# A change to a kernel

A Trainium2 kernel in raw Bass. Each change is traced through the code before it is run; then its result is given, and at the end why.

## The inputs

From the reference program:

~~~python
kernel_name = 'mk_flamingo_gated_d2_seqx_r8_aa52e5'
~~~

The reference program's inputs, by name, type and shape:

~~~text
x: float32 [32, 128, 128]
ctx_1024: float32 [32, 77, 128]
mask_BxSxS2_ik1: int32 [32, 128, 77]
mask_BxS2_bf0: bool [32, 77]
g_xattn: float32 [2]
g_ffn: float32 [2]
L0_xattn_Wq: float32 [128, 128]
L0_xattn_bq: float32 [128]
L0_xattn_Wk: float32 [128, 128]
L0_xattn_bk: float32 [128]
L0_xattn_Wv: float32 [128, 128]
L0_xattn_bv: float32 [128]
L0_xattn_ln_gamma: float32 [128]
L0_xattn_ln_beta: float32 [128]
L0_ffn_up: float32 [8, 256, 128]
L0_ffn_gate: float32 [8, 256, 128]
L0_ffn_down: float32 [8, 128, 256]
L0_ffn_router: float32 [8, 128]
L0_ffn_w_up_s: float32 [256, 128]
L0_ffn_w_gate_s: float32 [256, 128]
L0_ffn_w_down_s: float32 [128, 256]
L1_xattn_Wq: float32 [128, 128]
L1_xattn_bq: float32 [128]
L1_xattn_Wk: float32 [128, 128]
L1_xattn_bk: float32 [128]
L1_xattn_Wv: float32 [128, 128]
L1_xattn_bv: float32 [128]
L1_xattn_Wo: float32 [128, 128]
L1_xattn_bo: float32 [128]
L1_xattn_logit_scale: float32 [16]
L1_xattn_bias_table: float32 [257, 16]
L1_ffn_tile_sigs: float32 [8, 128]
L1_ffn_W: float32 [8, 128, 128]
L1_ffn_b: float32 [8, 128]
~~~

## The kernel

This version passes the check below. Parts that the changes do not touch are left out, as marked.

~~~python
from contextlib import ExitStack
import concourse.bass as bass
import numpy as np
from concourse import mybir
F32 = mybir.dt.float32
BF16 = mybir.dt.bfloat16
I32 = mybir.dt.int32
U32 = mybir.dt.uint32
U8 = mybir.dt.uint8
ALU = mybir.AluOpType
ACT = mybir.ActivationFunctionType
AX = mybir.AxisListType
# ... lines 13 to 15 left out
SK = 77
# ... lines 17 to 32 left out
PAIR = 2
NG = B // PAIR
QB = 8
NQ = B // QB
# ... lines 37 to 47 left out
ACT_SHARED = {("norm2", 0): (0, 4), ("xTs", 0): (4, 5), ("qs", 0): (5, 6), ("xTs", 1): (6, 7), ("pe0", 2): (7, 8)}
# ... lines 49 to 64 left out
C_FIRST = C_SEG + E * (QB + 1)
# ... lines 66 to 70 left out
def constants():
# ... lines 72 to 77 left out
    c[:, C_SEG:C_FIRST] = np.arange(E * (QB + 1)) % (QB + 1) != 0
# ... lines 79 to 99 left out
def wait(eng, sem, value):
    if isinstance(value, int) and value <= 0:
        return
    eng.wait_ge(sem, value)
# ... lines 104 to 118 left out
def written_out(n, stages):
    first = min(lag for _, lag in stages)
    for turn in range(n + max(lag for _, lag in stages) - first):
        for stage, lag in stages:
            item = turn - (lag - first)
            if 0 <= item < n:
                stage(item)
# ... lines 126 to 137 left out
def build(nc, a, out):
    with ExitStack() as ctx:
# ... lines 140 to 210 left out
        QH = [sb(f"QH{u}", [128, E, QB + 1]) for u in range(2)]
        upto = [sb(f"upto{u}", [128, E, QB + 1]) for u in range(2)]
# ... lines 213 to 224 left out
def everything(nc, sb, sem, sems, bank, a, out, m):
# ... lines 226 to 229 left out
    with nc.Block() as block:
# ... lines 231 to 241 left out
        def _(pe):
            h["pe_program"](pe)
            f["pe_program"](pe, h["s"]["wh"])
# ... lines 245 to 289 left out
def attend_0(nc, sb, sem, sems, bank, a, m, f, units):
# ... lines 291 to 308 left out
    xT = [halves(units["hT"][0][u], 0) for u in two]
    sm = [sb(f"sm{u}", [128, PAIR, SK]) for u in two]
# ... lines 311 to 324 left out
    best = sb("best", [128, QB])
    cand = sb("cand", [128, QB, E])
    where = sb("where", [128, E, QB])
    slotf = sb("slotf", [128, QB])
# ... lines 329 to 332 left out
    logit = bLG[:, 0:QB * E].rearrange("p (b e) -> p b e", b=QB)
    place = lambda q: (bLG if q == NQ - 1 else bMK if q == NQ - 2 else bSC)[:, 2 * S:2 * S + E * QB].rearrange("p (e b) -> p e b", e=E)
    s = sems("a", "w0 cen pe0 act0 stat var rs q xT xTs v v0 v1 mkr mk mb sc sm mx ex pT pTs u umv "
                  "iv inv z zg xmv inv1 xn1 xT2 xT2s lg sh cum rk wh slot")
# ... lines 337 to 341 left out
    spread = lambda t: t.rearrange("p (o d) -> p o d", o=1).to_broadcast([128, PAIR, D])
    late = [
        (m["padRi"][:, :], a["pad"].rearrange("(o n) -> o n", o=1).to_broadcast([128, B * SK])),
        (sorted_x[E * REGION:E * REGION + 512], a["spare"][E:E + 4].rearrange("t p d -> (t p) d")),
        (sorted_x[E * REGION + 512:E * REGION + DUMPS * 128], a["spare"][E:E + DUMPS - 4].rearrange("t p d -> (t p) d")),
        *[(m["wgu"][:, 2 * k:2 * k + 2, :], a["wgu"][:, 2 * k:2 * k + 2, :]) for k in range(E // 2)],
        *[(m["wdn"][:, 4 * k:4 * k + 4, :], a["wdn"][:, 4 * k:4 * k + 4, :]) for k in range(E // 4)],
        (m["w2"][:, :, :], a["w2"]), (m["b2"][:, :], a["b2"]),
    ]
    n_late = len(late)
    def sp_program(sp):
        def rows(k):
            sp.dma_start(X[:, PIECES[k]:PIECES[k + 1], :],
                         a["x"][PIECES[k]:PIECES[k + 1]].rearrange("b s d -> s b d")).then_inc(s_x[k], 16)
        def load(g):
            wait(sp, s["mkr"], g - 5)
            wait(sp, s["v"], g - 5)
            sp.dma_start(ctxT[g % 6][:, :], a["ctxT"][:, g, :]).then_inc(l_ctx[g % 6], 16)
            wait(sp, s["mb"], g - 2)
            sp.dma_start(mask[g % 3][:, :, :], a["mask"][:, pair(g), :]).then_inc(l_mask[g % 3], 16)
        rows(0)
        load(0)
        rows(1)
        load(1)
        rows(2)
        load(2)
        rows(3)
        load(3)
        rows(4)
        load(4)
        load(5)
        rows(5)
        load(6)
        sp.dma_start(m["wc"][:, :], a["wc"]).then_inc(m["s_wc"], 16)
        load(7)
        sp.dma_start(m["wide_qk"], bass.AP(tensor=a["table"].tensor, offset=128,
                                           ap=[[a["table"].shape[1], NH], [-1, 128], [1, SK]])).then_inc(m["s_window"], 16)
        for g in range(8, NG):
            load(g)
            sp.dma_start(*late[g - 8]).then_inc(s_late, 16)
        for dst, src in late[NG - 8:]:
            sp.dma_start(dst, src).then_inc(s_late, 16)
        sp.wait_ge(m["s_window"], 16)
        sp.dma_start(m["biasQ"][:, :, :], m["wide_qk"].rearrange("h q k -> q h k")).then_inc(m["s_bias"], 16)
    def pe_program(pe):
        pe.wait_ge(m["s_wa"], 16)
        nc.tensor.matmul(bMK[:, D + 1:D + 2], wkT, cols[:, 0:1], start=True, stop=True)
        pe.wait_ge(s["cen"], 2)
        nc.tensor.matmul(bMK[:, D + 2:D + 3], bv1B[:, :], cols[:, 1:2], start=True, stop=True)
        pe.wait_ge(s["cen"], 5)
        nc.tensor.matmul(bMK[:, 0:D], wkT, wqT, start=True, stop=True)
        nc.tensor.matmul(bMK[:, D:D + 1], wqT, cols[:, 1:2], start=True, stop=True).then_inc(s["pe0"], 1)
        pe.wait_ge(m["s_id"], 16)
        pe.wait_ge(s["act0"], 4)
        def rows_T(g):
            if g == 0 or piece_of(g) != piece_of(g - 1):
                pe.wait_ge(s_x[piece_of(g)], 16)
            wait(pe, s["xTs"], g)
            for b in range(PAIR):
                last = nc.tensor.transpose(bXT[:, b * 128:b * 128 + 128], X[:, PAIR * g + b, :], ident)
            last.then_inc(s["xT"], 1)
        def values(g):
            if g == 0:
                pe.wait_ge(m["s_wb"], 16)
            wait(pe, s["v1"], g)
            for b in range(PAIR):
                last = nc.tensor.matmul(bV[0:SK, b * 2 * D:(b + 1) * 2 * D], ctxT[g % 6][:, b * SK:(b + 1) * SK],
                                        wv01, start=True, stop=True)
            last.then_inc(s["v"], 1)
        def keys(g):
            pe.wait_ge(l_ctx[g % 6], 16 * (g // 6 + 1))
            wait(pe, s["mk"], g)
            nc.tensor.matmul(bMK[:, 0:PK], wqk[:, :], ctxT[g % 6][:, :], start=True, stop=True)
            if g == 0:
                pe.wait_ge(m["s_wb"], 16)
                pe.wait_ge(s["w0"], 2)
            nc.tensor.matmul(bMK[:, PK:2 * PK], wk1, ctxT[g % 6][:, :], start=True, stop=True)
            nc.tensor.matmul(BIAS, uqB[:, :], ctxT[g % 6][:, :], start=True, stop=False)
            pe.wait_ge(s["mb"], g + 1)
            nc.tensor.matmul(BIAS, identb[:, :], mb[g % 2][:, :, :].rearrange("p b k -> p (b k)"),
# ... lines 422 to 428 stand in the diff
                last = nc.tensor.matmul(bSC[:, b * SK:(b + 1) * SK], xT[g % 2][:, b, :], M[g % 2][:, b * SK:(b + 1) * SK],
                                        start=True, stop=True)
            last.then_inc(s["sc"], 1)
        def probs_T(g):
            pe.wait_ge(s["ex"], g + 1)
            wait(pe, s["pTs"], g)
            for b in range(PAIR):
                last = nc.tensor.transpose(bPT[0:SK, b * 128:b * 128 + 128], P[g % 2][:, b, :], ident)
            last.then_inc(s["pT"], 1)
        def weigh(g):
            pe.wait_ge(s["pTs"], g + 1)
            pe.wait_ge(s["v0"], g + 1)
            wait(pe, s["z"], g - 1)
            for b in range(PAIR):
                last = nc.tensor.matmul(U[g % 2][:, b, :], PT[g % 2][:, b, :], V0[g % 2][:, b, :], start=True, stop=True)
            last.then_inc(s["u"], 1)
# ... lines 445 to 451 stand in the diff
        def ranked(q):
            pe.wait_ge(s["cum"], q + 1)
            nc.tensor.matmul(place(q), ones[:, :], upto[q % 2][:, :, 1:QB + 1], start=True, stop=False)
            nc.tensor.matmul(place(q), tri, QH[q % 2][:, :, 1:QB + 1], start=False, stop=True).then_inc(s["rk"], 1)
# ... lines 456 to 462 stand in the diff
        def logits(g):
            q, i = divmod(g, QB // PAIR)
            pe.wait_ge(s["xT2s"], g + 1)
            for b in range(PAIR):
                last = nc.tensor.matmul(logit[:, PAIR * i + b, :], XNT[:, PAIR * g + b, :], router, start=True, stop=True)
            last.then_inc(s["lg"], 1)
        def unit(j):
            if j < EARLY:
                if j == 0:
                    pe.wait_ge(m["s_wc"], 16)
                    pe.wait_ge(s["sm"], NG)
                units["gate_up"](pe, j, 0)
                if j == 0:
                    pe.wait_ge(s["v1"], NG)
                units["gate_up"](pe, j, 1)
            if 0 < j <= EARLY:
                if j == 1:
                    pe.wait_ge(s["pTs"], NG)
                    pe.wait_ge(f["s_gate"], 1)
                units["down"](pe, j - 1)
        def warm(n):
            pe.wait_ge(s["v1"], NG)
            for k in range(n):
                nc.tensor.matmul(bV[:, 0:3 * PK], identb[:, :], mb[0][:, :, :].rearrange("p (o b) k -> p o (b k)", o=1)
                                 .to_broadcast([128, 3, PK]), start=True, stop=True)
        def before(table):
            def stage(g):
# ... lines 490 to 497 stand in the diff
        ranked(NQ - 1)
    def act_program(act):
        for dst, src, done in ((m["wa"][:, :], a["wa"], m["s_wa"]), (ident, a["cst"][:, C_IDENT:C_TRI], m["s_id"]),
                               (m["wb"][:, :], a["wb"], m["s_wb"]),
                               (m["rows"][:, :], a["rows"].rearrange("(o n) -> o n", o=1).to_broadcast([128, WR]), m["s_rows"]),
                               (cst[:, C_TRI:C_END], a["cst"][:, C_TRI:C_END], m["s_cst"])):
            act.dma_start(dst, src).then_inc(done, 16)
        act.wait_ge(s["pe0"], 1)
        nc.scalar.activation(uq[:, :], bMK[:, D + 1:D + 2], ACT.Copy).then_inc(s["act0"], 1)
        nc.scalar.activation(c0[:, :], bMK[:, D + 2:D + 3], ACT.Copy, scale=D ** -0.5).then_inc(s["act0"], 1)
        nc.scalar.activation(wqk[:, :], bMK[:, 0:D], ACT.Copy).then_inc(s["act0"], 1)
        nc.scalar.activation(m0[:, :], bMK[:, D:D + 1], ACT.Copy).then_inc(s["act0"], 1)
        act.wait_ge(m["s_rows"], 16)
        nc.scalar.activation(tg[:, :], gates, ACT.Tanh).then_inc(s["act0"], 1)
        nc.scalar.activation(qscale[:, :], cols[:, 4:5], ACT.Exp).then_inc(s["act0"], 1)
        def rows_T(g):
            act.wait_ge(s["xT"], g + 1)
            wait(act, s["sc"], g - 1)
            nc.scalar.activation(xT[g % 2][:, :, :].rearrange("p b s -> p (b s)"), bXT[:, 0:PAIR * S], ACT.Copy).then_inc(s["xTs"], 1)
        def keys(g):
            act.wait_ge(s["mkr"], g + 1)
            wait(act, s["sm"], g - 1)
            nc.scalar.activation(M[g % 2][:, :], bMK[:, 0:PK], ACT.Identity, bias=m0[:, 0:1])
            nc.scalar.activation(K1T[:, pair(g), :], bMK[:, PK:2 * PK].rearrange("p (b k) -> p b k", b=PAIR),
                                 ACT.Identity, bias=cols[:, 3:4])
            nc.scalar.activation(bias[g % 2][:, :, :].rearrange("p b k -> p (b k)"), BIAS, ACT.Identity,
                                 bias=c0[:, 0:1]).then_inc(s["mk"], 1)
        def values_1(g):
            act.wait_ge(s["v0"], g + 1)
            if g == 0:
                act.wait_ge(m["s_moved"], 1)
            src = bV[0:SK, :].rearrange("p (b l h d) -> p b l h d", b=PAIR, l=2, h=NH)
            for b in range(PAIR):
                last = nc.scalar.activation(V1[0:SK, :, PAIR * g + b, :], src[:, b, 1, :, :], ACT.Copy)
            last.then_inc(s["v1"], 1)
        def exps(g):
            act.wait_ge(s["mx"], g + 1)
            wait(act, s["pT"], g - 1)
            for b in range(PAIR):
                i = PAIR * g + b
                last = nc.scalar.activation(P[g % 2][:, b, :], sm[g % 2][:, b, :], ACT.Exp, bias=nmax[:, i:i + 1])
            last.then_inc(s["ex"], 1)
        def probs_T(g):
            act.wait_ge(s["pT"], g + 1)
            wait(act, s["u"], g - 1)
            nc.scalar.activation(PT[g % 2][:, :, :].rearrange("p b s -> p (b s)"), bPT[0:SK, 0:PAIR * S], ACT.Copy).then_inc(s["pTs"], 1)
        def norm1(g):
            act.wait_ge(s["inv1"], g + 1)
            for b in range(PAIR):
                last = nc.scalar.activation(XN[:, PAIR * g + b, 0:D], X[:, PAIR * g + b, :], ACT.Identity,
                                            bias=nb1[g % 2][:, b:b + 1], scale=r1[g % 2][:, b:b + 1])
# ... lines 549 to 562 stand in the diff
        dve.wait_ge(m["s_wa"], 16)
        dve.wait_ge(s["cen"], 1)
        nc.vector.tensor_scalar(bv1B[:, :], ones[:, :], cols[:, 0:1], None, ALU.mult).then_inc(s["cen"], 1)
        nc.vector.tensor_reduce(centre[:, :], wqT, AX.X, ALU.add).then_inc(s["cen"], 1)
        dve.wait_ge(s["cen"], 3)
        nc.vector.tensor_scalar(centre[:, :], centre[:, :], -1.0 / D, None, ALU.mult).then_inc(s["cen"], 1)
        dve.wait_ge(s["cen"], 4)
        nc.vector.tensor_scalar(wqT, wqT, centre[:, 0:1], None, ALU.add).then_inc(s["cen"], 1)
        step = [0]
        def count(ins):
            step[0] += 1
            ins.then_inc(s["stat"], 1)
        def then(ins):
            count(ins)
            dve.wait_ge(s["stat"], step[0])
        def stats(piece):
            dve.wait_ge(s_x[piece], 16)
            for b in range(PIECES[piece], PIECES[piece + 1]):
                last = nc.vector.bn_stats(stats0[:, b, :], X[:, b, :])
            last.then_inc(s["var"], 1)
        dve.wait_ge(s["act0"], 1)
        nc.vector.tensor_scalar(uqB[:, :], ones[:, :], uq[:, 0:1], D ** -0.5, ALU.mult, ALU.mult).then_inc(s["w0"], 1)
        dve.wait_ge(m["s_id"], 16)
        nc.vector.tensor_copy(identb[:, :], ident).then_inc(s["w0"], 1)
        def mask_bias(g):
            dve.wait_ge(l_mask[g % 3], 16 * (g // 3 + 1))
            wait(dve, s["mkr"], g - 1)
            nc.vector.tensor_scalar(mb[g % 2][:, :, :], mask[g % 3][:, :, :], 0.0, NEG, ALU.is_equal, ALU.mult).then_inc(s["mb"], 1)
            if g < 2:
                stats(g)
        def values_0(g):
            dve.wait_ge(s["v"], g + 1)
            wait(dve, s["u"], g - 1)
            if g == 0:
                dve.wait_ge(m["s_rows"], 16)
            src = bV[0:SK, :].rearrange("p (b l d) -> p b l d", b=PAIR, l=2)
            nc.vector.tensor_tensor(V0[g % 2][:, :, 0:D], src[:, :, 0, :],
                                    bv0[0:SK, :].rearrange("p (o d) -> p o d", o=1).to_broadcast([SK, PAIR, D]),
                                    ALU.add).then_inc(s["v0"], 1)
            if g == 0:
                dve.wait_ge(s["act0"], 5)
                for t in (gain, shift):
                    nc.vector.tensor_scalar(t, t, tg[:, 0:1], None, ALU.mult).then_inc(s["w0"], 1)
                dve.wait_ge(m["s_cst"], 16)
                nc.vector.tensor_copy(XN[:, :, D:D + 1], cst[:, C_ROW:C_OWN].rearrange("p (b o) -> p b o", o=1)).then_inc(s["w0"], 1)
                dve.wait_ge(s["w0"], 5)
        def shifted(g):
            dve.wait_ge(s["xT"], g + 1)
            x = X[:, pair(g), :]
            nc.vector.tensor_tensor(x, x, spread(shift), ALU.add).then_inc(s["sh"], 1)
        def masked(g):
            dve.wait_ge(s["sc"], g + 1)
            dve.wait_ge(s["rs"], piece_of(g) + 1)
            wait(dve, s["ex"], g - 1)
            for b in range(PAIR):
                i = PAIR * g + b
                last = nc.vector.scalar_tensor_tensor(out=sm[g % 2][:, b, :], in0=SCO[:, b, :], scalar=rstd0[:, i:i + 1],
                                                      in1=bias[g % 2][:, b, :], op0=ALU.mult, op1=ALU.add)
            last.then_inc(s["sm"], 1)
            dve.wait_ge(s["sm"], g + 1)
            nc.vector.tensor_reduce(nmax[:, pair(g)], sm[g % 2][:, :, :], AX.X, ALU.max, negate=True).then_inc(s["mx"], 1)
            if g + 2 < NG and piece_of(g + 2) != piece_of(g + 1):
                stats(piece_of(g + 2))
        def attend_stats(g):
            u = g % 2
            dve.wait_ge(s["u"], g + 1)
            wait(dve, s["inv"], g - 1)
            for b in range(PAIR):
                last = nc.vector.bn_stats(st[u][:, b, :], U[u][:, b, 0:D])
            count(last)
            nc.vector.tensor_scalar(es[u][:, :], U[u][:, :, D], EPS ** 0.5, None, ALU.mult)
            apart(dve, started)
            dve.wait_ge(s["stat"], step[0])
            for b in range(PAIR):
                last = nc.vector.bn_aggr(mv[u][:, b, :], st[u][:, b, :])
            last.then_inc(s["umv"], 1)
        def centred(g):
            u = g % 2
            dve.wait_ge(s["umv"], g + 1)
            wait(dve, s["zg"], g - 1)
            for b in range(PAIR):
                last = nc.vector.scalar_tensor_tensor(out=z[u][:, b, :], in0=U[u][:, b, 0:D], scalar=mv[u][:, b, 0:1],
                                                      in1=gain, op0=ALU.subtract, op1=ALU.mult)
            last.then_inc(s["z"], 1)
        def residual(g):
            u = g % 2
            dve.wait_ge(s["inv"], g + 1)
            dve.wait_ge(s["sh"], g + 1)
            dve.wait_ge(s["z"], g + 1)
            wait(dve, s["inv1"], g - 1)
            for b in range(PAIR):
                x = X[:, PAIR * g + b, :]
                last = nc.vector.scalar_tensor_tensor(out=x, in0=z[u][:, b, :], scalar=ru[u][:, b:b + 1], in1=x,
                                                      op0=ALU.mult, op1=ALU.add)
            last.then_inc(s["zg"], 1)
            apart(dve, started)
            dve.wait_ge(s["zg"], g + 1)
            for b in range(PAIR):
                last = nc.vector.bn_stats(st1[u][:, b, :], X[:, PAIR * g + b, :])
            count(last)
            apart(dve, started)
            dve.wait_ge(s["stat"], step[0])
            for b in range(PAIR):
                last = nc.vector.bn_aggr(mv1[u][:, b, :], st1[u][:, b, :])
            last.then_inc(s["xmv"], 1)
        def route(g):
            q, i = divmod(g, QB // PAIR)
            if i != QB // PAIR - 1:
                return
            own, flat = QH[q % 2], lambda t: t[:, :, :].rearrange("p e b -> p (e b)")
            over = lambda t: t.rearrange("p (b o) -> p b o", o=1).to_broadcast([128, QB, E])
            dve.wait_ge(s["lg"], g + 1)
            then(nc.vector.tensor_reduce(best[:, :], logit, AX.X, ALU.max))
            then(nc.vector.tensor_tensor(cand[:, :, :], logit, over(best[:, :]), ALU.is_equal))
            then(nc.vector.tensor_tensor(cand[:, :, :], cand[:, :, :],
                                         rankrow.rearrange("p (o e) -> p o e", o=1).to_broadcast([128, QB, E]), ALU.mult))
            then(nc.vector.tensor_reduce(best[:, :], cand[:, :, :], AX.X, ALU.max))
            if q == 0:
                nc.vector.tensor_copy(own[:, :, 0], firsts)
            else:
                nc.vector.tensor_copy(own[:, :, 0], upto[(q - 1) % 2][:, :, QB])
            then(nc.vector.tensor_tensor(own[:, :, 1:QB + 1].rearrange("p e b -> p b e"), cand[:, :, :], over(best[:, :]),
                                         ALU.is_equal))
            nc.vector.tensor_tensor_scan(flat(upto[q % 2]), segments, flat(own), 0.0, ALU.mult, ALU.add).then_inc(s["cum"], 1)
        def slots(g):
            q, i = divmod(g, QB // PAIR)
            if i != QB // PAIR - 1:
                return
            dve.wait_ge(s["rk"], q + 1)
            nc.vector.tensor_tensor(where[:, :, :], place(q), QH[q % 2][:, :, 1:QB + 1], ALU.mult).then_inc(s["wh"], 1)
            dve.wait_ge(s["wh"], 2 * q + 1)
            nc.vector.tensor_reduce(slotf[:, :], where[:, :, :].rearrange("p e b -> p b e"), AX.X, ALU.add).then_inc(s["wh"], 1)
            dve.wait_ge(s["wh"], 2 * q + 2)
            nc.vector.tensor_copy(slot[:, q * QB:(q + 1) * QB], slotf[:, :]).then_inc(s["slot"], 1)
        def unit(j):
            if j == 0:
                dve.wait_ge(m["s_wc"], 16)
                wds = m["wds"]
                nc.vector.tensor_scalar(wds, wds, tg[:, 2:3], None, ALU.mult).then_inc(f["s_gate"], 1)
            if j < EARLY:
                for k in range(HC):
# ... lines 704 to 710 stand in the diff
        nc.vector.tensor_tensor(qbias[:, :], cols[:, 2:3], qscale[:, :], ALU.mult)
    def scatter(pool, b):
        pool.wait_ge(s["slot"], b // QB + 1)
        nc.gpsimd.indirect_dma_start(sorted_x, bass.IndirectOffsetOnAxis(ap=slot[:, b:b + 1], axis=0),
                                     XN[:, b, :], None).then_inc(f["s_scat"], 16)
    def pool_program(pool):
        nc.gpsimd.memset(V1[:, :, :, :], 0.0).then_inc(m["s_moved"], 1)
        nc.gpsimd.memset(power[:, :], -0.5).then_inc(s["q"], 1)
        nc.gpsimd.memset(minus[:, :], -1.0).then_inc(s["q"], 1)
        nc.gpsimd.memset(m["epsD"][:, :], D * EPS).then_inc(s["q"], 1)
        nc.gpsimd.memset(m["quarter"][:, :], D / 4.0).then_inc(s["q"], 1)
        for u in two:
            nc.gpsimd.memset(V0[u][:, :, D:D + 1], 1.0)
        nc.gpsimd.memset(m["onesb"][:, :], 1.0 / 32)
        step = [0]
        def count(ins):
            step[0] += 1
            ins.then_inc(s["iv"], 1)
        def then(ins):
            count(ins)
            pool.wait_ge(s["iv"], step[0])
        def invert(piece):
            k = slice(PIECES[piece], PIECES[piece + 1])
            var, total, st0 = var0[:, k], sum0[:, k], stats0[:, k, :]
            wide = lambda t: m[t][:, 0:1].to_broadcast([128, PIECES[piece + 1] - PIECES[piece]])
            pool.wait_ge(s["var"], piece + 1)
            count(nc.gpsimd.tensor_tensor(var, st0[:, :, 1], st0[:, :, 4], ALU.subtract))
            then(nc.gpsimd.tensor_tensor(total, st0[:, :, 2], st0[:, :, 5], ALU.add))
            count(nc.gpsimd.tensor_tensor(var, var, var, ALU.mult))
            then(nc.gpsimd.tensor_tensor(total, total, wide("epsD"), ALU.add))
            then(nc.gpsimd.tensor_tensor(var, var, wide("quarter"), ALU.mult))
            then(nc.gpsimd.tensor_tensor(var, var, total, ALU.add))
            nc.gpsimd.tensor_tensor(rstd0[:, k], var, power[:, k], ALU.pow).then_inc(s["rs"], 1)
        pool.wait_ge(s["q"], 4)
        for k in range(4):
            invert(k)
        def inv_std0(g):
            u = g % 2
            pool.wait_ge(s["umv"], g + 1)
            wait(pool, s["zg"], g - 1)
            then(nc.gpsimd.tensor_tensor(vr[u][:, :], es[u][:, :], es[u][:, :], ALU.mult))
            then(nc.gpsimd.tensor_tensor(vr[u][:, :], vr[u][:, :], mv[u][:, :, 1], ALU.add))
            nc.gpsimd.tensor_tensor(ru[u][:, :], vr[u][:, :], power[:, 0:PAIR], ALU.pow).then_inc(s["inv"], 1)
            if g + 4 < NG and piece_of(g + 4) > 3 and piece_of(g + 4) != piece_of(g + 3):
                invert(piece_of(g + 4))
        def inv_std1(g):
            u = g % 2
            pool.wait_ge(s["xmv"], g + 1)
            wait(pool, s["xn1"], g - 1)
            count(nc.gpsimd.tensor_tensor(ve1[u][:, :], mv1[u][:, :, 1], eps[:, 0:1].to_broadcast([128, PAIR]), ALU.add))
            then(nc.gpsimd.tensor_tensor(nm1[u][:, :], mv1[u][:, :, 0], minus[:, 0:1].to_broadcast([128, PAIR]), ALU.mult))
            then(nc.gpsimd.tensor_tensor(r1[u][:, :], ve1[u][:, :], power[:, 0:PAIR], ALU.pow))
            nc.gpsimd.tensor_tensor(nb1[u][:, :], nm1[u][:, :], r1[u][:, :], ALU.mult).then_inc(s["inv1"], 1)
        def moved(g):
            if g >= QB // PAIR:
                scatter(pool, g - QB // PAIR)
        written_out(NG, [(inv_std0, 0), (inv_std1, 1), (moved, 4)])
    return locals()
def feed_forward_0(nc, sb, sem, sems, bank, a, m, units):
    X, XN, XNT, ones, ident, sgn, s_late = (m[k] for k in ("X", "XN", "XNT", "ones", "ident", "sgn", "s_late"))
    tilestart, bases, tile_experts, tile_rows, fill_rows = (m[k] for k in ("tilestart", "bases", "tile_experts", "tile_rows", "fill_rows"))
    sorted_x, routed, tg, bv1B, wo1, bo1 = (m[k] for k in ("sorted_x", "routed", "tg", "bv1B", "wo1", "bo1"))
    wgs, wus, wds, wgu, wdn, w2, b2 = (m[k] for k in ("wgs", "wus", "wds", "wgu", "wdn", "w2", "b2"))
    V1, VF, moves = m["V1"], m["VF"], m["moves"]
    padi = sb("padi", [1, E], I32)
    pad = sb("pad", [1, E])
    ends = sb("ends", [1, E])
    past = sb("past", [1, NTILE, E])
    skip = sb("skip", [1, NTILE])
    tef = sb("tef", [1, WORDS, PER_WORD])
    packed = sb("packed", [1, WORDS])
    two, WAYS = range(2), 4
    sg, hT, apart_s = units["sg"], units["hT"], units["s"]
    xs = [sb(f"xs{w}", [128, D + 1]) for w in range(WAYS)]
    to = sb("to", [128, NTILE], U32)
    xsT = [sb(f"xsT{u}", [128, 128]) for u in two]
    act_g = [sb(f"actg{u}", [128, H]) for u in two]
    hid = [sb(f"hid{u}", [128, H]) for u in two]
    hidT = [sb(f"hidT{u}", [128, HC, 128]) for u in two]
    ys = [sb(f"ys{w}", [128, D]) for w in range(WAYS)]
# ... lines 791 to 802 left out
    e = sems("e", "xT xTs h silu hid hT hTs y to ys")
# ... lines 804 to 807 left out
    def sp_program(sp, n_late):
# ... lines 809 to 816 left out
        for t in range(NTILE):
            row = sp.value_load(tile_rows[0:1, t:t + 1], min_val=0, max_val=E * REGION + (DUMPS - 1) * 128)
            wait(sp, e["xT"], t - WAYS + 1)
# ... lines 820 to 825 left out
    def pool_program(pool, scatter):
        for b in range(NG - QB // PAIR, B):
# ... lines 828 to 833 left out
    def pe_program(pe, s_wh):
# ... lines 835 to 862 left out
        def rows_T(t):
# ... lines 864 to 866 left out
            wait(pe, e["xTs"], t - 1)
            nc.tensor.transpose(bX[t % 2][:, 0:128], xs[t % WAYS][:, 0:D], ident).then_inc(e["xT"], 1)
# ... lines 869 to 876 left out
        def up(t):
            pe.wait_ge(e["xTs"], t + 1)
# ... lines 879 to 898 left out
        for t in range(-2, NTILE + 2):
            if 0 <= t < NTILE:
                up(t)
            if 0 <= t + 2 < NTILE:
                lookup(t + 2)
                rows_T(t + 2)
# ... lines 905 to 908 left out
    def act_program(act):
# ... lines 910 to 917 left out
        def rows_T(t):
            act.wait_ge(e["xT"], t + 1)
            wait(act, e["h"], t - 1)
            nc.scalar.activation(xsT[t % 2][:, :], bX[t % 2][:, 0:128], ACT.Copy).then_inc(e["xTs"], 1)
# ... lines 922 to 929 left out
        for t in range(-2, NTILE + 1):
            if 0 <= t < NTILE:
                silu(t)
            if 0 <= t + 2 < NTILE:
                rows_T(t + 2)
# ... lines 935 to 1017 left out
def attend_1(nc, sb, sem, sems, bank, out, m, f, units):
# ... lines 1019 to 1074 left out
    s = sems("d", "set clear x2 x2b st2 mv2 v2 nb2 xn2 xT xTs q qs kb vp sc sb mx su lo ex pT pTs pv os oT "
# ... lines 1076 to 1082 left out
    def pe_program(pe):
# ... lines 1084 to 1094 left out
        def norm_T(b, u):
            pe.wait_ge(s["xn2"], b + 1)
            wait(pe, s["qs"], b)
            nc.tensor.transpose(bA[:, 0:128], xn2[u][:, :], ident).then_inc(s["xT"], 1)
        def queries(b, u):
            pe.wait_ge(s["xTs"], b + 1)
            nc.tensor.matmul(bA[:, 0:128], wq1[:, :], xn2T[u][:, :], start=True, stop=True).then_inc(s["q"], 1)
        def scores(half):
# ... lines 1103 to 1116 left out
        def probs_T(n):
# ... lines 1118 to 1125 left out
        def weigh(n):
# ... lines 1127 to 1201 left out
        drain = {
            B + 2: [(signature, 5), (weigh(0), 3), (probs_T(2), 3), (weigh(1), 3), (probs_T(3), 3), (project, 4),
                    (choice_T, 5), (weigh(2), 3), (maps(0), 5), (weigh(3), 3), (maps(1), 5), (heads_T, 3),
# ... lines 1205 to 1209 left out
        pipeline(pe, B, [
            (signature, 5), (weigh(0), 3), (probs_T(2), 3), (weigh(1), 3), (probs_T(3), 3), (choice_T, 5),
            (project, 4), (weigh(2), 3), (maps(0), 5), (scores(1), 2), (weigh(3), 3), (maps(1), 5),
            (shared("queries"), 0), (queries, 1), (shared("T0"), 0), (probs_T(0), 2), (heads_T, 3),
            (picked_bias, 5), (shared("sc01"), 0), (scores(0), 1), (norm3_T, 4), (probs_T(1), 2),
            (mixed_T, 3), (shared("norm_T"), 0), (norm_T, 0)], drain=drain)
    def act_program(act):
# ... lines 1217 to 1222 left out
        def norm_T(b, u):
            act.wait_ge(s["xT"], b + 1)
            wait(act, s["q"], b - 1)
            nc.scalar.activation(xn2T[u][:, :], bA[:, 0:128], ACT.Copy).then_inc(s["xTs"], 1)
# ... lines 1227 to 1231 left out
        def exps(h):
# ... lines 1233 to 1238 left out
        def probs_T(n):
# ... lines 1240 to 1246 left out
        def norm2(b, u):
            act.wait_ge(s["nb2"], b + 1)
            wait(act, s["xT"], b - 1)
# ... lines 1250 to 1272 left out
        pipeline(act, B, [
            (shared("pe0"), 0), (probs_T(0), 2), (shared("norm2"), 0), (norm2, 0), (norm3_T, 4),
            (probs_T(1), 2), (mixed_T, 3), (shared("xTs"), 0), (norm_T, 0), (probs_T(2), 2), (choice_T, 4),
            (probs_T(3), 2), (exps(0), 1), (heads, 2), (shared("qs"), 0), (queries, 0), (norm3, 3)])
# ... lines 1277 to 1286 left out
    def dve_program(dve):
# ... lines 1288 to 1342 left out
        def residual(b, u):
# ... lines 1344 to 1386 left out
        drain = {B + 2: [(choose, 5), (residual, 4), (pick(0), 5), (mix, 3), (pick(1), 5), (add_bias, 5)],
                 B + 3: [(residual, 4), (choose, 5), (pick(0), 5)],
                 B + 4: [(choose, 5), (pick(1), 6), (add_bias, 6), (pick(0), 5), (pick(1), 5), (add_bias, 5)]}
        pipeline(dve, B, [
            (choose, 5), (shared("bias0"), 0), (bias(0), 2), (shared("max0"), 0), (maxima(0), 2),
            (residual, 4), (pick(0), 5), (shared("bias2"), 0), (bias(1), 2),
            (shared("stats2"), 0), (stats2, 0), (pick(1), 5), (shared("max1"), 0), (maxima(1), 2),
            (add_bias, 5), (shared("mix"), 0), (mix, 3), (shared("sub1"), 0), (subtract(1), 2)], drain=drain)
    def pool_program(pool):
# ... lines 1396 to 1398 left out
        def keys(b, u):
# ... lines 1400 to 1403 left out
        def values(b, u):
# ... lines 1405 to 1451 left out
        pipeline(pool, B, [
            (inv2, 1), (values, 2), (total, 6), (keys, 1), (with_bias, 2), (stream, 0), (inv3, 4)],
# ... lines 1454 to 1468 left out
def kernel(**inputs):
# ... lines 1470 to 1475 left out
    arrays = {
        "x": i("x"),
        "ctxT": i("ctx_1024").transpose(2, 0, 1).reshape(D, NG, PAIR * SK),
# ... lines 1479 to 1504 left out
~~~

## The check

Each version is built for the chip and then run in the instruction-level simulator with its race detector on. The run must end, and the outputs must be finite and agree with the reference within bounds. A version can fail by a data race, a semaphore race, a deadlock, NaN or inf, wrong values, a read of memory that it has not written, or a refusal by the build. The simulator fills memory that was never written with NaN and refuses most reads of bytes that still belong to an earlier tile. The race detector takes semaphore waits and drains, with what follows from them, as order. Queue order serves between TensorE's matmuls and transposes, except in the row-tile case below; on another engine it does not order a compute instruction's write after an earlier compute instruction's read, whatever the distance. It also counts as data races, when nothing orders them, two engines on one PSUM bank and 32-partition quadrant, reads included; two matmuls from different row tiles of one tiling mode into one bank and quadrant; and two Pool instructions in which different Q7 cores both read or both write the same 16 partitions, the cores being counted from each operand's start partition. A wait on an engine's compute instruction covers its earlier compute instructions. Most reads of SBUF or PSUM bytes last written under another tensor's name are refused, padding included.

## Change 1, to the kernel above

~~~diff
--- before.py
+++ after.py
@@ -422,7 +422,7 @@
                              start=False, stop=True).then_inc(s["mkr"], 1)
         def scores(g):
             wait(pe, s["sm"], g)
-            wait(pe, s["wh"], 2 * ((g - 11) // (QB // PAIR)) + 1)
+            wait(pe, s["wh"], 2 * ((g - 12) // (QB // PAIR)) + 1)
             pe.wait_ge(s["xTs"], g + 1)
             pe.wait_ge(s["mk"], g + 1)
             for b in range(PAIR):
@@ -445,7 +445,7 @@
         def norm1_T(g):
             pe.wait_ge(s["xn1"], g + 1)
             wait(pe, s["xT2s"], g)
-            pe.wait_ge(s["xTs"], min(g + 6, NG))
+            pe.wait_ge(s["xTs"], min(g + 7, NG))
             for b in range(PAIR):
                 last = nc.tensor.transpose(bT2[:, b * 128:b * 128 + 128], XN[:, PAIR * g + b, 0:D], ident)
             last.then_inc(s["xT2"], 1)
@@ -456,7 +456,7 @@
         def ranks(g):
             q, i = divmod(g, QB // PAIR)
             if i == QB // PAIR - 1 and q < NQ - 1:
-                wait(pe, s["sm"], min(g + 7, NG))
+                wait(pe, s["sm"], min(g + 8, NG))
                 if q == NQ - 2:
                     pe.wait_ge(s["mk"], NG)
                 ranked(q)
@@ -490,8 +490,8 @@
                 if g in table:
                     warm(table[g])
             return stage
-        written_out(NG, [(before({14: 7, 15: 3}), 7), (norm1_T, 7), (rows_T, 1), (values, 3), (weigh, 4), (before({15: 6}), 4),
-                         (keys, 0), (probs_T, 3), (ranks, 8), (scores, 1), (before({13: 2, 14: 2, 15: 2}), 7), (logits, 7), (unit, 18)])
+        written_out(NG, [(before({14: 7, 15: 3}), 8), (norm1_T, 8), (rows_T, 1), (values, 3), (weigh, 4), (before({15: 6}), 4),
+                         (keys, 0), (probs_T, 3), (ranks, 9), (scores, 1), (before({13: 2, 14: 2, 15: 2}), 8), (logits, 8), (unit, 18)])
         warm(8)
         pe.wait_ge(s["cum"], NQ)
         nc.tensor.matmul(bLG[:, 0:E], ones[:, :], upto[(NQ - 1) % 2][:, :, QB], start=True, stop=True).then_inc(f["s_count"], 1)
@@ -549,14 +549,14 @@
             last.then_inc(s["xn1"], 1)
         def norm1_T(g):
             act.wait_ge(s["xT2"], g + 1)
-            act.wait_ge(s["xT"], min(g + 7, NG))
+            act.wait_ge(s["xT"], min(g + 8, NG))
             nc.scalar.activation(XNT[:, pair(g), :], bT2[:, 0:PAIR * S].rearrange("p (b s) -> p b s", b=PAIR),
                                  ACT.Copy).then_inc(s["xT2s"], 1)
         def unit(j):
             if j < EARLY:
                 for k in range(HC):
                     units["silu"](act, j, k)
-        written_out(NG, [(unit, 19), (values_1, 3), (norm1, 6), (probs_T, 3), (keys, 0), (exps, 2), (rows_T, 0), (norm1_T, 6)])
+        written_out(NG, [(unit, 19), (values_1, 3), (norm1, 6), (probs_T, 3), (keys, 0), (exps, 2), (rows_T, 0), (norm1_T, 7)])
     def dve_program(dve):
         nc.vector.memset(ones[:, :], 1.0).then_inc(s["cen"], 1)
         nc.vector.memset(eps[:, :], EPS).then_inc(started, 1)
@@ -704,7 +704,7 @@
                     units["product"](dve, j, k)
             if 0 < j <= EARLY:
                 units["add"](dve, j - 1)
-        written_out(NG, [(route, 10), (values_0, 5), (attend_stats, 6), (shifted, 5), (centred, 6), (residual, 7), (masked, 3), (slots, 10), (mask_bias, 0), (unit, 20)])
+        written_out(NG, [(route, 11), (values_0, 5), (attend_stats, 6), (shifted, 5), (centred, 6), (residual, 7), (masked, 3), (slots, 11), (mask_bias, 0), (unit, 20)])
         dve.wait_ge(s["act0"], 6)
         nc.vector.tensor_scalar(qscale[:, :], qscale[:, :], 4.0, HD ** -0.5, ALU.min, ALU.mult).then_inc(s["cen"], 1)
         dve.wait_ge(s["cen"], 6)
~~~

### Trace

**Step 1, the hunks.**
- PE `scores`: `s["wh"]` target from `(g - 11)` to `(g - 12)`; bank bSC.
- PE `norm1_T`: `xTs` target g+6 to g+7; bT2, bXT.
- PE `ranks`: `sm` target g+7 to g+8; bSC, bMK.
- PE schedule: `norm1_T`, `logits` and two warm stages go from lag 7 to 8, `ranks` from 8 to 9; `unit` stays at 18.
- ACT: `norm1_T` waits `xT` ≥ min(g+8, NG), and its lag goes from 6 to 7.
- DVE: `route` and `slots` go from lag 10 to 11; `unit` stays at 20.

No shape or tile changes. `written_out` has smallest lag 0, so item = turn − lag. Warm keys end at 15 and `warm` waits `v1` ≥ NG. This fits NG = 16, NQ = 4 and four groups per q.

**Step 2, scores wait.** Could `scores` write bSC while `slots` reads `place(0)`?
- `ranked(0)` now comes at PE turn 12. `scores(11)` follows in the same turn with target 2·(−1)+1 = −1, so it does not wait.
- `slots(3)` comes at DVE turn 14, where `masked(11)` precedes it with `dve.wait_ge(s["sc"], g + 1)` = 12. Hence `scores(11)` has finished before the read.
- `scores(12)`, turn 13, waits `wh` ≥ 1, the increment on the reading `tensor_tensor`.

For q=1, `ranked(1)` is at turn 16 and `scores(15)` follows it. `masked(15)` at DVE turn 18 waits `sc` ≥ 16, then `slots(7)` reads. Both sides are ordered, and the columns are disjoint (0:154 against 256 up).

**Step 3, ranks against masked reads.** `ranked(0)` waits `sm` ≥ 11. The last score issued before it is `scores(10)` in turn 11, read by `masked(10)`, which makes `sm` 11: exact. For g=7, `sm` ≥ 15 covers `scores(14)` of turn 15. For g=11, min(19,16)=16, plus `mk` ≥ 16 for bMK. The waits match the new positions.

**Step 4, the wait that disappeared.** `scores(15)` formerly required `wh` ≥ 3; now it requires only 1. If `EARLY` is above 0, `unit(0)` at PE turn 18 waits `sm` ≥ NG before `gate_up`. That wait suggests bSC, though the bank is in lines left out. Could it overwrite `place(1)` before `slots(7)` reads? `sm` = 16 comes from `masked(15)`, ahead of `slots(7)` in DVE turn 18, so it does not cover the read. Earlier in PE turn 18, however, stands `weigh(14)` with `pe.wait_ge(s["v0"], g + 1)` = 15. `values_0(14)` is at DVE turn 19, after `slots(7)`. A wait on an engine's compute instruction covers its earlier compute instructions, so the PSUM read is finished. The hole is closed by that line.

**Step 5, bT2 and bXT.** The wait pattern implies one bank.
- PE `norm1_T(g)` stands at turn g+8. The last `rows_T` before it is g+6, whose ACT read makes `xTs` = g+7, the new target.
- PE `rows_T(g+7)` comes next, giving `xT` = g+8. ACT `norm1_T(g)` at ACT turn g+7 waits for precisely this, after ACT `rows_T(g+7)` in its own queue.
- The next PE writer is `norm1_T(g+1)`, held by `xT2s` ≥ g+1.

First trip g=0: `xTs` ≥ 7, `xT` ≥ 8. Middle g=8: 15 and 16. Last g=15: 16 and 16. All are reachable, and no PE write overlaps the ACT read.

**Step 6, bLG.** Could `logits(4)` overwrite what `route(3)` reads? `logits(4)` is at turn 12, after `ranks(3)`, which waits `cum` ≥ 1, the last instruction of `route(3)`. The q=1 and q=2 boundaries are turns 16 and 20 with the same order. `ranked(3)` follows `pe.wait_ge(s["cum"], NQ)`.

**Step 7, deadlock around q=0.** `ranked(0)`, PE 12, needs `route(3)`, DVE 14. That needs `logits(3)`, PE 11, and ACT `norm1_T(3)`, turn 10. DVE turns 12 and 13 need at most `scores(10)` (PE 11), `values(8)` (PE 11), `weigh(7)` (PE 11) and `mkr` 12 (`keys(11)`, PE 11). All precede. In DVE 14, up to `slots(3)`, the needs are `values(9)`, `weigh(8)` and `scores(11)`, all PE 12; `weigh(8)` needs `v0` 9 from DVE 13. `scores(12)` at PE 13 needs `slots(3)`, whose needs end at PE 12. No cycle.

**Step 8, Pool.** `scatter(0)` blocks Pool turn 8 until `slots(3)`, now DVE 14. Before it DVE needs `inv` ≥ 8 for `residual(7)` and `rs` for group 11, inverted no later than `inv_std0(7)`. Pool has passed both. Pool turn 8 itself needs `umv` 9 and `xmv` 8, from `attend_stats(8)` and `residual(7)`, ahead of `slots(3)`. `scatter(8)`, Pool 16, waits `slots(7)`, DVE 18; `inv_std0(15)` and `inv_std1(14)` are already past, and `inv_std1(15)` waits `residual(15)` of DVE 22 just before it. DVE never waits back.

**Step 9, ends.** `ranked(1)`, PE 16, needs `route(7)`, DVE 18, which follows `masked(14)` in DVE 17 with `sc` 15 from PE 15. `ranked(2)`, PE 20, needs `route(11)`, DVE 22, so DVE `unit(1)` of turn 21 must finish. Any inputs it has come from PE `unit(1)` at turn 19 and ACT at 20. That holds. `slots(15)`, DVE 26, waits `rk` 4, issued after all PE units. A PE `down(k)` would get stuck only if its product came at DVE turn 26 or later, k ≥ 6. Formerly the bound was k ≥ 5, so the shift loosens it; EARLY is not printed.

**Step 10, buffers and warm stages.** QH and upto rotate by two q: `route(q)` at DVE 4q+14 follows `slots(q−2)` at 4q+6, which waited `rk`, so PE has read them. XNT is not rotated. By PE turn 18 logits through group 10 have waited for XNT; which slice `gate_up` reads is left out, an early unit needing late groups being unlikely. Warm matmuls move one turn later among PE instructions and wait `v1` ≥ 16. Whether units use bV is left out, but the lag-4 warm at turn 19 already lies between `unit(0)` and `unit(1)` and is not moved.

**Step 11, weighing.** Lags and targets shift together. The riskiest new access, if `EARLY` is above 0, is a unit's write near `place(1)` once `wh` ≥ 3 is gone; `weigh(14)`'s `v0` ≥ 15 closes it. What remains uncertain is in unseen unit code. The forecast is a pass.

Verdict before the run: it passes the check (chance of passing: 87 in 100).

### Result

The version passed the check. It also gave the right result on a Trainium2 chip.

## Why change 1 passed

A near version deadlocked:

~~~text
DeadlockException: Deadlock detected!
simulate(): machine quiescent with 5 timeline(s) still parked — deadlock:
  Core 0: DVE waits for PE, PE waits for DVE.
  Core 0: DVE is stuck at I-10306 (EventSemaphore, just before kernel.py:619): a_sc (Sem224) is 11 and must be >= 12. PE I-3216 (Matmult, kernel.py:429) would add 1, but comes 2 instructions after I-3214, where PE is stuck; 4 more instructions would add to it.
  Core 0: PE is stuck at I-3214 (EventSemaphore, just before kernel.py:429): a_wh (Sem245) is 0 and must be >= 1. DVE I-10312 (TensorTensor, kernel.py:692) would add 1, but comes 4 instructions after I-10306, where DVE is stuck; 7 more instructions would add to it.
[cut]
~~~

From that version to this one:

~~~diff
--- before.py
+++ after.py
@@ -423,5 +423,5 @@
         def scores(g):
             wait(pe, s["sm"], g)
-            wait(pe, s["wh"], 2 * ((g - 11) // (QB // PAIR)) + 1)
+            wait(pe, s["wh"], 2 * ((g - 12) // (QB // PAIR)) + 1)
             pe.wait_ge(s["xTs"], g + 1)
             pe.wait_ge(s["mk"], g + 1)
@@ -457,5 +457,5 @@
             q, i = divmod(g, QB // PAIR)
             if i == QB // PAIR - 1 and q < NQ - 1:
-                wait(pe, s["sm"], min(g + 7, NG))
+                wait(pe, s["sm"], min(g + 8, NG))
                 if q == NQ - 2:
                     pe.wait_ge(s["mk"], NG)
~~~

The delicate place is bank bSC, where `scores` shares space with `place(0)`. With `ranks` at lag 9, `ranked(0)` is issued in PE turn 12, just before `scores(11)`. The first score behind the DVE read of `place(0)` must therefore be `scores(12)`.

`wait(pe, s["wh"], 2 * ((g - 12) // (QB // PAIR)) + 1)` says exactly this: it gives −1 for g=11, so no wait, and 1 for g=12 to 15.

The near version kept `(g - 11)`, so g=11 required `wh` ≥ 1. That increment belongs to `slots(3)`, which follows `masked(11)` in DVE turn 14, and `masked(11)` needs `sc` ≥ 12, which only `scores(11)` supplies. The message shows this pair: DVE stuck with `a_sc` 11, needing 12, and PE stuck with `a_wh` 0, needing 1. The four further `sc` increments are groups 12 to 15, which identifies group 11.

Dropping the wait for g=11 does not expose the `place(0)` read: `masked(11)` has waited for `scores(11)` to finish before `slots(3)` reads. `scores(12)` then waits for the increment on the reading `tensor_tensor`. The rule comes from the code: a wait may not require an increment that lies behind its own result.

The trace in hindsight. The forecast was right. Steps 2 and 7 decided it: `scores(11)` goes unblocked, `masked(11)` protects the `place(0)` read, and `slots(3)`, which `scores(12)` waits for, needs nothing later than PE turn 12.

Recounting the turns, targets and values of steps 2 to 9 gives the same numbers. Step 8's "DVE never waits back" is false as written: `residual` waits on Pool's `inv` and `inv1`. The true fact is that no DVE wait of `attend_0` needs a Pool instruction behind `scatter(8)`, since `inv_std0(15)` and `inv_std1(15)` both precede it.

Step 4's bank for `gate_up`, step 5's shared bank, and step 10's XNT slices and use of bV rested on left-out lines, as did EARLY in step 9. The pass settles these doubts for the simulator; the right chip result shows no harm in that run.

To carry over. When pipeline lags of a stage that shares a PSUM bank are shifted, recompute the group index in the bank's release wait. Check that the first group made to wait is not one whose result the releasing engine needs before it releases.
